# A change to a kernel

A Trainium2 kernel in Tile for eight cores. Each change is traced through the code before it is run; then its result is given, and at the end why.

## The inputs

From the reference program:

~~~python
kernel_name = 'mk_decoder_postln_d1_seqx_r8_94738b'
~~~

The reference program's inputs, by name, type and shape, before any split over the cores:

~~~text
x: bfloat16 [8, 256, 128]
ctx_1024: bfloat16 [8, 512, 128]
L0_attn_Wq: bfloat16 [128, 128]
L0_attn_bq: bfloat16 [128]
L0_attn_Wk: bfloat16 [128, 128]
L0_attn_bk: bfloat16 [128]
L0_attn_Wv: bfloat16 [128, 128]
L0_attn_bv: bfloat16 [128]
L0_attn_Wo: bfloat16 [128, 128]
L0_attn_bo: bfloat16 [128]
L0_xattn_Wq: bfloat16 [128, 128]
L0_xattn_bq: bfloat16 [128]
L0_xattn_Wk: bfloat16 [128, 128]
L0_xattn_bk: bfloat16 [128]
L0_xattn_Wv: bfloat16 [128, 128]
L0_xattn_bv: bfloat16 [128]
L0_xattn_Wo: bfloat16 [128, 128]
L0_xattn_bo: bfloat16 [128]
L0_ffn_router_w: bfloat16 [8, 128]
L0_ffn_gate_w: bfloat16 [8, 352, 128]
L0_ffn_up_w: bfloat16 [8, 352, 128]
L0_ffn_down_w: bfloat16 [8, 128, 352]
~~~

## The kernel

This version passes the check below.

~~~python
import numpy as np
import concourse.bass as bass
import concourse.tile as tile
from concourse import mybir
from concourse.libnrt import PhysicalAddress, get_dma_mask_from_physical, logical_to_physical_core_id
F32 = mybir.dt.float32
BF16 = mybir.dt.bfloat16
F16 = mybir.dt.float16
I32 = mybir.dt.int32
ACT = mybir.ActivationFunctionType
ALU = mybir.AluOpType
AX = mybir.AxisListType
ET = mybir.EngineType
GROUPS = [list(range(8))]
N_TOK = 256
N_CTX = 512
D = 128
H = 16
E = 8
NE = 8
FF = 352
SCALE = float(1.0 / np.sqrt(8.0))
SHIFT1 = -14.0
SHIFT2 = -5.0
EPS = 1e-5
MAGIC = 1594953841.7
RA = -2.2533051957380437
RB = 2.282518791203062
def input_shard_spec():
    ax = ("core_a", "core_b", "hbm")
    return {
        "x": (ax, None, None),
        "ctx_1024": (ax, None, None),
        "L0_ffn_gate_w": (ax, None, None),
        "L0_ffn_up_w": (ax, None, None),
        "L0_ffn_down_w": (ax, None, None),
    }
def kernel(tc, ins, outs):
    nc = tc.nc
    out = outs[0]
    with (
        tc.sbuf_pool(name="cst", bufs=1) as cst,
        tc.sbuf_pool(name="wrk", bufs=2) as wrk,
        tc.psum_pool(name="pmm", bufs=1) as pmm,
        tc.psum_pool(name="pav", bufs=1) as pav,
        tc.psum_pool(name="psc", bufs=3) as psc,
        tc.manual_schedule(engines={ET.PE, ET.Activation, ET.DVE}),
    ):
        def mm_tile(shape, dtype=F32, name="mm"):
            return pmm.tile(shape, dtype, tag="mm", name=name)
        def sc_tile(shape, dtype=F32, name="sc"):
            return psc.tile(shape, dtype, tag="sc", name=name)
        V, S, T, G = nc.vector, nc.scalar, nc.tensor, nc.gpsimd
        a = "L0_attn_"
        b = "L0_xattn_"
        def row(key):
            return ins[key][:].rearrange("(o d) -> o d", o=1)
        def col(key):
            return ins[key][:].rearrange("(p o) -> p o", o=1)
        def c(shape, dtype, name):
            return cst.tile(shape, dtype, name=name)
        x_sb = c([128, 2, D], BF16, "x_sb")
        nc.sync.dma_start(out=x_sb[:], in_=ins["x"][0].rearrange("(p t) d -> p t d", t=2))
        W = {}
        def load_w(eng, key, name):
            W[name] = c([D, D], BF16, name)
            eng.dma_start(out=W[name][:], in_=ins[key][:, :])
        load_w(nc.scalar, a + "Wk", "wk")
        bq_c = c([128, 1], BF16, "bq_c")
        nc.sync.dma_start(out=bq_c[:], in_=col(a + "bq"))
        load_w(nc.scalar, a + "Wq", "wq")
        rw_sb = c([NE, D], BF16, "rw_sb")
        nc.scalar.dma_start(out=rw_sb[:], in_=ins["L0_ffn_router_w"][:, :])
        load_w(nc.sync, a + "Wv", "wv")
        load_w(nc.sync, a + "Wo", "wo")
        ctx_sb = c([128, 4, D], BF16, "ctx_sb")
        nc.sync.dma_start(out=ctx_sb[:], in_=ins["ctx_1024"][0].rearrange("(p t) d -> p t d", t=4))
        load_w(nc.sync, b + "Wk", "wkx")
        load_w(nc.sync, b + "Wq", "wqx")
        load_w(nc.sync, b + "Wv", "wvx")
        S.preload_act_table_set("natural_log_exp_and_others")
        ones = c([128, 128], BF16, "ones")
        V.memset(ones[:], 1.0)
        idb = c([128, 128], BF16, "idb")
        G.memset(idb[:], 1.0)
        G.affine_select(out=idb[:], in_=idb[:], compare_op=ALU.is_equal, fill=0.0, base=0,
                        pattern=[[-1, 128]], channel_multiplier=1)
        ip = c([128, 1], I32, "ip")
        G.iota(ip[:], pattern=[[0, 1]], base=0, channel_multiplier=1)
        idf = c([128, 128], F32, "idf")
        bv_c = c([128, 1], BF16, "bv_c")
        G.dma_start(out=bv_c[:], in_=col(a + "bv"))
        bo_r = c([128, D], BF16, "bo_r")
        V.memset(bo_r[:], 0.0)
        G.dma_start(out=bo_r[0:1, :], in_=row(a + "bo"))
        bqx_r = c([1, D], BF16, "bqx_r")
        G.dma_start(out=bqx_r[:], in_=row(b + "bq"))
        bvx_r = c([128, D], BF16, "bvx_r")
        V.memset(bvx_r[:], 0.0)
        G.dma_start(out=bvx_r[0:1, :], in_=row(b + "bv"))
        rank8 = c([128, NE], F32, "rank8")
        G.iota(rank8[:], pattern=[[-1, NE]], base=NE, channel_multiplier=0, allow_small_or_imprecise_dtypes=True)
        wox = c([128, D], BF16, "wox")
        nc.sync.dma_start(out=wox[:], in_=ins[b + "Wo"][:, :])
        gu_n = c([128, 2, 3, D], BF16, "gu_n")
        dn_n = c([128, 384], BF16, "dn_n")
        V.memset(gu_n[:, :, 2, :], 0.0)
        V.memset(dn_n[:, 352:384], 0.0)
        for k, key in enumerate(("L0_ffn_gate_w", "L0_ffn_up_w")):
            nc.sync.dma_start(
                out=gu_n[:, k, 0:2, :], in_=ins[key][0, 0:256, :].rearrange("(c p) d -> p c d", p=128))
            nc.sync.dma_start(out=gu_n[0:96, k, 2, :], in_=ins[key][0, 256:352, :])
        nc.sync.dma_start(out=dn_n[:, 0:352], in_=ins["L0_ffn_down_w"][0])
        box_c = c([128, 1], BF16, "box_c")
        nc.sync.dma_start(out=box_c[:], in_=col(b + "bo"))
        eps_t = c([128, 1], F32, "eps_t")
        V.memset(eps_t[:], EPS)
        warm = mm_tile([128, 4, 128], name="warm")
        def warm_up(n):
            for i in range(n):
                T.matmul(warm[:, i % 4, :], lhsT=ones[:], rhs=ones[:], start=True, stop=True)
        warm_up(18)
        one0 = c([128, 128], BF16, "one0")
        V.memset(one0[:], 0.0)
        V.memset(one0[0:1, :], 1.0)
        v2 = c([128, 2, D + 1], F32, "v2")
        V.memset(v2[:, :, D:], 1.0)
        v_aug = c([128, 4, H, 32], F16, "v_aug")
        bq_pad = c([128, 4, 4, 4, E], BF16, "bq_pad")
        V.memset(bq_pad[:], 0.0)
        wq_rep = c([128, 4, 4, 4, E], BF16, "wq_rep")
        wk_rep = c([128, 4, 4, 4, E], BF16, "wk_rep")
        def gje(t):
            return t[:].rearrange("p (j g e) -> p g j e", g=4, j=4)
        for src, dst in ((W["wkx"], wk_rep), (W["wqx"], wq_rep)):
            for r in range(4):
                G.tensor_copy(out=dst[:, :, :, r, :], in_=gje(src))
        for r in range(4):
            G.tensor_copy(out=bq_pad[0:1, :, :, r, :], in_=gje(bqx_r))
        G.memset(v_aug[:].rearrange("p t h e -> p (t h e)").bitcast(F32),
                 float(np.array([0x3C003C00], dtype=np.uint32).view(np.float32)[0]))
        p = sc_tile([128, 256], BF16)
        for t in range(2):
            T.transpose(p[:, t * 128:(t + 1) * 128], x_sb[:, t, :], idb[:])
        warm_up(3)
        xT = c([128, 256], BF16, "xT")
        V.tensor_copy(out=xT[:], in_=p[:])
        bq_f = c([128, 1], F32, "bq_f")
        V.tensor_copy(out=bq_f[:], in_=bq_c[:])
        pk = sc_tile([128, 256], name="pk")
        T.matmul(pk[:], lhsT=W["wk"][:], rhs=xT[:], start=True, stop=True)
        pq = sc_tile([128, 256], name="pq")
        T.matmul(pq[:], lhsT=W["wq"][:], rhs=xT[:], start=True, stop=True)
        pv = sc_tile([128, 256], name="pv")
        T.matmul(pv[:], lhsT=W["wv"][:], rhs=xT[:], start=True, stop=True)
        warm_up(3)
        kT = c([128, 256], F32, "kT")
        S.activation(kT[:], pk[:], ACT.Copy)
        qT = c([128, 256], F32, "qT")
        V.tensor_scalar(out=qT[:, 0:128], in0=pq[:, 0:128], scalar1=bq_f[:], scalar2=SCALE, op0=ALU.add, op1=ALU.mult)
        bv_f = c([128, 1], F32, "bv_f")
        V.tensor_copy(out=bv_f[:], in_=bv_c[:])
        V.tensor_scalar(out=qT[:, 128:], in0=pq[:, 128:], scalar1=bq_f[:], scalar2=SCALE, op0=ALU.add, op1=ALU.mult)
        wo_f = c([128, 128], F32, "wo_f")
        V.tensor_copy(out=wo_f[:], in_=W["wo"][:])
        vT = c([128, 256], F32, "vT")
        S.activation(vT[:], pv[:], ACT.Identity, bias=bv_f[:])
        P1 = c([128, 2, 2, 128], F32, "P1")
        def self_scores(t):
            ss = sc_tile([128, 256], name="ss")
            for k in range(2):
                T.matmul(ss[:, k * 128:(k + 1) * 128], lhsT=kT[:, k * 128:(k + 1) * 128],
                         rhs=qT[:, t * 128:(t + 1) * 128], start=True, stop=True)
            return ss
        def self_exp(t, ss):
            S.activation(P1[:, t].rearrange("p a b -> p (a b)"), ss[:], ACT.Exp, bias=SHIFT1)
        ss0 = self_scores(0)
        self_exp(0, ss0)
        rb = c([D, D + NE], BF16, "rb")
        rwl = c([D, NE], BF16, "rwl")
        ra_f = c([128, D + NE], F32, "ra_f")
        box_bc = c([128, 128], BF16, "box_bc")
        woT = c([128, 128], BF16, "woT")
        rsum = c([NE, 1], F32, "rsum")
        rmean = c([NE, 1], F32, "rmean")
        rwc = c([NE, D], F32, "rwc")
        G.tensor_copy(out=rb[:, 0:D], in_=idb[:])
        G.tensor_copy(out=ra_f[:, 0:D], in_=wox[:])
        G.tensor_copy(out=box_bc[:], in_=box_c[:].to_broadcast([128, 128]))
        V.tensor_copy(out=idf[:], in_=idb[:])
        V.tensor_reduce(out=rsum[:], in_=rw_sb[:], axis=AX.X, op=ALU.add)
        V.tensor_scalar(out=rmean[:], in0=rsum[:], scalar1=1.0 / D, scalar2=None, op0=ALU.mult)
        V.tensor_scalar(out=rwc[:], in0=rw_sb[:], scalar1=rmean[:], scalar2=None, op0=ALU.subtract)
        pvp = [sc_tile([128, 128], name="pvp0"), sc_tile([128, 128], name="pvp1")]
        for t in range(2):
            T.matmul(pvp[t][:], lhsT=one0[:], rhs=bo_r[:], start=True, stop=False)
            T.matmul(pvp[t][:], lhsT=vT[:, t * 128:(t + 1) * 128], rhs=wo_f[:], start=False, stop=True)
        V.tensor_copy(out=v2[:, 0, 0:D], in_=pvp[0][:])
        S.activation(v2[:, 1, 0:D], pvp[1][:], ACT.Copy)
        pc = sc_tile([128, 512], BF16, name="pc")
        for t in range(4):
            T.transpose(pc[:, t * 128:(t + 1) * 128], ctx_sb[:, t, :], idb[:])
        cT = c([128, 512], BF16, "cT")
        S.activation(cT[:], pc[:], ACT.Copy)
        def self_out(t, po):
            for k in range(2):
                T.matmul(po[:], lhsT=P1[:, t, k, :], rhs=v2[:, k, :], start=(k == 0), stop=(k == 1))
        def ln_stats(z, name):
            st = wrk.tile([128, 6], F32, tag=name + "st", name=name + "st")
            V.bn_stats(out=st[:], in_=z)
            mv = wrk.tile([128, 2], F32, tag=name + "mv", name=name + "mv")
            V.bn_aggr(out=mv[:], in_=st[:])
            return mv
        def rstd_act(mv, name, eps):
            lnv = wrk.tile([128, 1], F32, tag=name + "ln", name=name + "ln")
            S.activation(lnv[:], mv[:, 1:2], ACT.Ln, bias=eps)
            rs = wrk.tile([128, 1], F32, tag=name + "rs", name=name + "rs")
            S.activation(rs[:], lnv[:], ACT.Exp, scale=-0.5)
            return rs
        def rstd_steps(v, name):
            y = wrk.tile([128, 1], F32, tag=name + "y", name=name + "y")
            V.tensor_scalar(out=y[:].bitcast(I32), in0=v[:].bitcast(I32), scalar1=-0.5, scalar2=MAGIC,
                            op0=ALU.mult, op1=ALU.add)
            yield y
            tt = wrk.tile([128, 1], F32, tag=name + "t", name=name + "t")
            V.scalar_tensor_tensor(out=tt[:], in0=y[:], scalar=v[:], in1=y[:], op0=ALU.mult, op1=ALU.mult)
            yield y
            u = wrk.tile([128, 1], F32, tag=name + "u", name=name + "u")
            V.scalar_tensor_tensor(out=u[:], in0=tt[:], scalar=RA, in1=tt[:], op0=ALU.add, op1=ALU.mult)
            yield y
            r = wrk.tile([128, 1], F32, tag=name + "r", name=name + "r")
            V.scalar_tensor_tensor(out=r[:], in0=u[:], scalar=RB, in1=y[:], op0=ALU.add, op1=ALU.mult)
            yield r
        def rstd_seed(mv, name):
            v = wrk.tile([128, 1], F32, tag=name + "v", name=name + "v")
            V.tensor_scalar(out=v[:], in0=mv[:, 1:2], scalar1=EPS, scalar2=None, op0=ALU.add)
            return v
        l1z, l1m, l1e, l1r = {}, {}, {}, {}
        def run(gen, n=99):
            for _ in range(n):
                if next(gen, "end") == "end":
                    break
        recs = c([128, 34], F32, "recs")
        lims = c([128, 2, 34], F32, "lims")
        G.memset(lims[:, 0, 0:32], 1.0 / 32768.0)
        G.memset(lims[:, 1, 0:32], 20.0)
        G.memset(lims[:, 0, 32:34], 1e-30)
        G.memset(lims[:, 1, 32:34], 1e20)
        def self_ln(t, po):
            z = wrk.tile([128, 128], F32, tag="z1", name="z1")
            V.scalar_tensor_tensor(out=z[:], in0=x_sb[:, t, :], scalar=po[:, D:D + 1], in1=po[:, 0:D],
                                   op0=ALU.mult, op1=ALU.add)
            l1z[t] = z
            yield
            s6 = wrk.tile([128, 6], F32, tag="l1st", name="l1st")
            V.bn_stats(out=s6[:], in_=z[:])
            epsd = recs[:, 32 + t:33 + t]
            V.tensor_scalar(out=epsd, in0=po[:, D:D + 1], scalar1=po[:, D:D + 1], scalar2=EPS,
                            op0=ALU.mult, op1=ALU.mult)
            l1e[t] = epsd
            yield
            mv = wrk.tile([128, 2], F32, tag="l1mv", name="l1mv")
            V.bn_aggr(out=mv[:], in_=s6[:])
            l1m[t] = mv
            yield
        def self_rstd(t):
            v = wrk.tile([128, 1], F32, tag="l1v", name="l1v")
            V.tensor_scalar(out=v[:], in0=l1m[t][:, 1:2], scalar1=l1e[t], scalar2=None, op0=ALU.add)
            yield
            for y in rstd_steps(v, "l1"):
                yield
            l1r[t] = y
        def x1_of(z, mv, rs):
            x1 = wrk.tile([128, 128], F32, tag="x1", name="x1")
            V.tensor_scalar(out=x1[:], in0=z[:], scalar1=mv[:, 0:1], scalar2=rs[:], op0=ALU.subtract, op1=ALU.mult)
            return x1
        x1T = [None, None]
        q_sb = [c([128, 4, 128], BF16, "q%d" % t) for t in range(2)]
        def x1_transposed(t, x1, alloc):
            p = alloc([128, 128])
            T.transpose(p[:], x1[:], idf[:])
            x1_split(t, p)
        def x1_split(t, p):
            xh = c([128, 128], BF16, "x1h%d" % t)
            xl = c([128, 128], BF16, "x1l%d" % t)
            V.tensor_copy(out=xh[:], in_=p[:])
            V.tensor_tensor(out=xl[:], in0=p[:], in1=xh[:], op=ALU.subtract)
            x1T[t] = (xh, xl)
        def q_proj(t, tile_, gs=range(4), first=0, parts=(0, 1, 2)):
            lhs = (bq_pad, wq_rep, wq_rep)
            rhs = (ones,) + x1T[t]
            for i in parts:
                for g in gs:
                    T.matmul(tile_[:, g, :], lhsT=lhs[i][:, g].rearrange("p j r e -> p (j r e)"), rhs=rhs[i][:],
                             start=(i == 0 and g == first), stop=(i == 2), skip_group_check=True)
        def q_split(t, tile_, gs, between=None, eng=None):
            qh = wrk.tile([128, 4, 128], BF16, tag="qh", name="qh")
            if eng is V:
                V.tensor_copy(out=qh[:, gs, :], in_=tile_[:, gs, :])
            else:
                S.activation(qh[:, gs, :], tile_[:, gs, :], ACT.Copy)
            if between is not None:
                run(between, 1)
            V.scalar_tensor_tensor(out=q_sb[t][:, gs, :], in0=qh[:, gs, :], scalar=nmask[:], in1=tile_[:, gs, :],
                                   op0=ALU.mult, op1=ALU.add)
        k_sb = [c([128, N_CTX], BF16, "k%d" % g) for g in range(4)]
        def k_mm(g, pk=None):
            if pk is None:
                pk = sc_tile([128, 512], name="pkx")
            T.matmul(pk[:], lhsT=wk_rep[:, g].rearrange("p j r e -> p (j r e)"), rhs=cT[:], start=True, stop=True)
            return pk
        def k_low(g, kh, pk, cs=slice(0, 512)):
            V.scalar_tensor_tensor(out=k_sb[g][:, cs], in0=kh[:, cs], scalar=nmaskk[:], in1=pk[:, cs],
                                   op0=ALU.mult, op1=ALU.add)
        pr = mm_tile([128, 128], name="pr")
        T.transpose(pr[:, 0:NE], rwc[:], idf[0:NE, 0:NE])
        po0 = pav.tile([128, D + 1], F32, tag="av", name="po0")
        self_out(0, po0)
        nmask = c([128, 1], F32, "nmask")
        nmaskk = c([128, 1], F32, "nmaskk")
        ipb = c([128, 1], I32, "ipb")
        ipk = c([128, 1], I32, "ipk")
        V.tensor_scalar(out=ipb[:], in0=ip[:], scalar1=16, scalar2=None, op0=ALU.bitwise_and)
        V.tensor_scalar(out=ipk[:], in0=ip[:], scalar1=8, scalar2=None, op0=ALU.bitwise_and)
        V.tensor_scalar(out=nmask[:], in0=ipb[:], scalar1=-1.0 / 16, scalar2=None, op0=ALU.mult)
        V.tensor_scalar(out=nmaskk[:], in0=ipk[:], scalar1=-1.0 / 8, scalar2=None, op0=ALU.mult)
        V.tensor_copy(out=rb[:, D:], in_=pr[:, 0:NE])
        pk0 = k_mm(0)
        ss1 = self_scores(1)
        V.tensor_tensor(out=rwl[:], in0=pr[:, 0:NE], in1=rb[:, D:], op=ALU.subtract)
        prw = mm_tile([128, 128], BF16, name="prw")
        T.transpose(prw[:], wox[:], idb[:])
        run(self_ln(0, po0))
        nlow = c([128, 128], BF16, "nlow")
        V.tensor_scalar(out=nlow[:], in0=idb[:], scalar1=nmaskk[:], scalar2=None, op0=ALU.mult)
        V.tensor_copy(out=woT[:], in_=prw[:])
        kh0 = wrk.tile([128, 512], BF16, tag="kh", name="kh")
        S.activation(kh0[:], pk0[:], ACT.Copy)
        rs0 = rstd_act(l1m[0], "l1", l1e[0])
        k_low(0, kh0, pk0, slice(0, 192))
        self_exp(1, ss1)
        x1 = x1_of(l1z[0], l1m[0], rs0)
        k_low(0, kh0, pk0, slice(192, 512))
        pk1 = pav.tile([128, 512], F32, tag="av", name="pk1")
        k_mm(1, pk1)
        prx = mm_tile([128, NE], name="prx")
        T.matmul(prx[:], lhsT=woT[:], rhs=rb[:, D:], start=True, stop=False)
        T.matmul(prx[:], lhsT=woT[:], rhs=rwl[:], start=False, stop=True)
        V.tensor_copy(out=ra_f[:, D:], in_=prx[:])
        p_x1 = sc_tile([128, 128], name="px1")
        pk2 = sc_tile([128, 512], name="pkx")
        pk3 = sc_tile([128, 512], name="pkx")
        kh1 = wrk.tile([128, 512], BF16, tag="kh", name="kh")
        S.activation(kh1[:], pk1[:], ACT.Copy)
        x1_transposed(0, x1, lambda shape: p_x1)
        k_mm(3, pk3)
        k_mm(2, pk2)
        kh3 = wrk.tile([128, 512], BF16, tag="kh", name="kh")
        S.activation(kh3[:], pk3[:], ACT.Copy)
        kh2 = wrk.tile([128, 512], BF16, tag="kh2", name="kh2")
        S.activation(kh2[:], pk2[:], ACT.Copy)
        k_low(1, kh1, pk1)
        pq0 = mm_tile([128, 4, 128], name="pq0")
        q_proj(0, pq0)
        T.matmul(pk2[:], lhsT=nlow[:], rhs=kh2[:], start=False, stop=True, skip_group_check=True)
        pvx = pav.tile([128, 4, 128], F32, tag="av", name="pvx")
        for t in range(4):
            T.matmul(pvx[:, t, :], lhsT=one0[:], rhs=bvx_r[:], start=True, stop=False)
            T.matmul(pvx[:, t, :], lhsT=cT[:, t * 128:(t + 1) * 128], rhs=W["wvx"][:], start=False, stop=True)
        k_low(3, kh3, pk3)
        q_split(0, pq0, slice(0, 1))
        S.activation(k_sb[2][:], pk2[:], ACT.Copy)
        S.activation(v_aug[:, :, :, 0:E], pvx[:].rearrange("p t (h e) -> p t h e", e=E), ACT.Copy)
        q_split(0, pq0, slice(1, 4), eng=V)
        av = [None, None]
        px = {}
        st = [{}, {}]
        def filler(t, g, n):
            if (t, g) not in px:
                px[t, g] = [sc_tile([128, 2, 4, 128], name="psx") for _ in range(2)]
            for i in range(n):
                T.matmul(px[t, g][0][:, 0, i % 4, :], lhsT=ones[:], rhs=ones[:], start=True, stop=True)
        def scores(t, g, mT=None):
            filler(t, g, 0)
            tiles = px[t, g]
            for kc in range(4):
                for j in range(4):
                    h = 4 * j + g
                    if mT is not None:
                        T.matmul(tiles[j // 2][:, j % 2, kc, :], lhsT=sel[:, h:h + 1].to_broadcast([128, 128]),
                                 rhs=mT[:], start=True, stop=False)
                    T.matmul(tiles[j // 2][:, j % 2, kc, :],
                             lhsT=k_sb[g][32 * j:32 * j + 32, kc * 128:(kc + 1) * 128],
                             rhs=q_sb[t][32 * j:32 * j + 32, g, :], start=mT is None, stop=True)
        def exps(t, g, i, bias=SHIFT2):
            P = wrk.tile([128, 2, 4, 128], F16, tag="Px", name="Px", bufs=6)
            S.activation(P[:], px[t, g][i][:], ACT.Exp, bias=bias, scale=SCALE)
            px[t, g][i] = P
        ov = [c([128, 4, 4, E], F32, "ov%d" % t) for t in range(2)]
        avp = {}
        def av_tile(shape, dtype=F32, name="av"):
            return pav.tile(shape, dtype, tag="av", name=name)
        def avs(t, g, alloc=av_tile):
            p = alloc([128, 128], name="avx")
            for kc in range(4):
                for j in range(4):
                    T.matmul(p[32 * j:32 * j + 32, :], lhsT=v_aug[:, kc, 4 * j + g, :],
                             rhs=px[t, g][j // 2][:, j % 2, kc, :], start=(kc == 0), stop=(kc == 3))
            avp[t, g] = p
        tqs = [c([128, 4, 4, 32], F32, "tq%d" % t) for t in range(2)]
        def tq(t, g):
            V.transpose(tqs[t][:, g].rearrange("p a b -> p (a b)"), avp[t, g][:])
        def norm(t, g0, g1):
            k = 16 * t + 4 * g0
            n = g1 - g0
            rec = recs[:, k:k + 4 * n].rearrange("p (g b o) -> p g b o", b=4, o=1)
            V.reciprocal(out=rec, in_=tqs[t][:, g0:g1, :, E:E + 1])
            yield
            V.tensor_tensor(out=ov[t][:, :, g0:g1, :].rearrange("p b g e -> p g b e"), in0=tqs[t][:, g0:g1, :, 0:E],
                            in1=rec.to_broadcast([128, n, 4, E]), op=ALU.mult)
            yield
        def o_T(t):
            st[t]["oT"] = c([128, 128], F32, "oT%d" % t)
            V.transpose(st[t]["oT"][:], ov[t][:].rearrange("p b g e -> p (b g e)"))
        wall = c([128, NE, 6 * 128], BF16, "wall")
        wv4 = wall[:].rearrange("p e (c i) -> p e c i", i=128)
        wall_d = c([128, NE, 384], BF16, "wall_d")
        wm = c([128, 9, 128], BF16, "wm")
        def spread(dst, src):
            with tc.collective(replica_groups=GROUPS, shared_outs=[dst[:]], sems=1) as cc:
                (recv,) = cc.sems
                inc = cc.remote_dma_broadcast_einops(
                    dst[:], src.rearrange("p a b -> p (a b)"), remote_sem=recv, repeat="R p f -> S p R f")
                cc.wait_inc(recv, inc, acquire=[dst[:]])
        def side_gu():
            pg = mm_tile([128, 6, 128], BF16, name="gT")
            for i in range(6):
                T.transpose(pg[:, i, :], gu_n[:, i // 3, i % 3, :], idb[:])
            yield
            V.tensor_copy(out=wm[:, 0:6, :], in_=pg[:])
            spread(wall, wm[:, 0:6, :])
            yield
        def side_dn():
            pd = av_tile([128, 3, 128], BF16, name="dT")
            for i in range(3):
                T.transpose(pd[:, i, :], dn_n[:, i * 128:(i + 1) * 128], idb[:])
            yield
            V.tensor_copy(out=wm[:, 6:9, :], in_=pd[:])
            spread(wall_d, wm[:, 6:9, :])
            yield
        def z_base(t, alloc):
            xh, xl = x1T[t]
            zz = alloc([128, D + NE], name="zz")
            lg = zz[:, D:]
            T.matmul(zz[:], lhsT=box_bc[:], rhs=rb[:], start=True, stop=False)
            T.matmul(zz[:], lhsT=xh[:], rhs=rb[:], start=False, stop=False)
            T.matmul(zz[:], lhsT=xl[:], rhs=rb[:], start=False, stop=False)
            T.matmul(lg, lhsT=box_bc[:], rhs=rwl[:], start=False, stop=False, skip_group_check=True)
            T.matmul(lg, lhsT=xh[:], rhs=rwl[:], start=False, stop=False, skip_group_check=True)
            st[t]["zz"], st[t]["lg"] = zz, lg
        def z_out(t):
            T.matmul(st[t]["zz"][:], lhsT=st[t]["oT"][:], rhs=ra_f[:], start=False, stop=True)
        def route(t):
            zz, lg = st[t]["zz"], st[t]["lg"]
            s6 = wrk.tile([128, 6], F32, tag="l2st", name="l2st")
            V.bn_stats(out=s6[:], in_=zz[:, 0:D])
            mx = wrk.tile([128, 1], F32, tag="mx", name="mx")
            V.tensor_reduce(out=mx[:], in_=lg, axis=AX.X, op=ALU.max)
            yield
            mv = wrk.tile([128, 2], F32, tag="l2mv", name="l2mv")
            V.bn_aggr(out=mv[:], in_=s6[:])
            cand = wrk.tile([128, NE], F32, tag="cand", name="cand")
            V.scalar_tensor_tensor(out=cand[:], in0=lg, scalar=mx[:], in1=rank8[:], op0=ALU.is_equal, op1=ALU.mult)
            yield
            v = rstd_seed(mv, "l2")
            mr = wrk.tile([128, 1], F32, tag="mr", name="mr")
            V.tensor_reduce(out=mr[:], in_=cand[:], axis=AX.X, op=ALU.max)
            yield
            steps = rstd_steps(v, "l2")
            next(steps)
            mask = c([128, NE], BF16, "mask%d" % t)
            V.tensor_scalar(out=mask[:], in0=cand[:], scalar1=mr[:], scalar2=None, op0=ALU.is_equal)
            st[t]["mask"] = mask
            yield
            for y in steps:
                yield
            x2b = c([128, 128], BF16, "x2b%d" % t)
            V.tensor_scalar(out=x2b[:], in0=zz[:, 0:D], scalar1=mv[:, 0:1], scalar2=y[:],
                            op0=ALU.subtract, op1=ALU.mult)
            st[t]["x2"] = x2b
            st[t]["xm"] = c([128, NE, 128], BF16, "xm%d" % t)
        def both(*gens):
            gens = list(gens)
            while gens:
                gens = [q for q in gens if next(q, "end") != "end"]
        def m_T(t, alloc):
            p = alloc([128, NE, 128], BF16, name="mT")
            for e in range(NE):
                T.transpose(p[:, e, :], st[t]["mask"][:, e:e + 1].to_broadcast([128, 128]), idb[:])
            st[t]["mp"] = p
        def x2_T(t, alloc):
            p = alloc([128, 128], BF16, name="x2T")
            T.transpose(p[:], st[t]["x2"][:], idb[:])
            st[t]["x2p"] = p
        def x2_copy(t):
            x2T = c([128, 128], BF16, "x2T%d" % t)
            V.tensor_copy(out=x2T[:], in_=st[t]["x2p"][:])
            st[t]["x2T"] = x2T
        def m_copy(t, i):
            if i == 0:
                st[t]["M"] = c([128, NE, 128], BF16, "M%d" % t)
            S.activation(st[t]["M"][:, 4 * i:4 * i + 4, :], st[t]["mp"][:, 4 * i:4 * i + 4, :], ACT.Copy)
        def xmask(t, i, m, x):
            V.tensor_tensor(out=st[t]["xm"][:, 4 * i:4 * i + 4, :], in0=st[t][m][:, 4 * i:4 * i + 4, :],
                            in1=st[t][x][:, None, :].to_broadcast([128, 4, 128]), op=ALU.mult)
        def gate_up(t, ci, k, tiles, es=range(NE)):
            if "gu" not in st[t]:
                st[t]["gu"] = {}
                st[t]["sg"] = c([128, 384], BF16, "sg%d" % t)
                st[t]["hh"] = c([128, 384], BF16, "hh%d" % t)
            if k == 0 and es[0] == 0:
                st[t]["gu"][ci] = tiles(ci)
            for e in es:
                T.matmul(st[t]["gu"][ci][:, k, :], lhsT=wv4[:, e, 3 * k + ci, :],
                         rhs=st[t]["xm"][:, e, :], start=(e == 0), stop=(e == NE - 1))
        def silu(t, ci):
            S.activation(st[t]["sg"][:, ci * 128:(ci + 1) * 128], st[t]["gu"][ci][:, 0, :], ACT.Silu)
        def hmul(t, ci):
            cs = slice(ci * 128, (ci + 1) * 128)
            V.tensor_tensor(out=st[t]["hh"][:, cs], in0=st[t]["sg"][:, cs], in1=st[t]["gu"][ci][:, 1, :], op=ALU.mult)
        def hmask(t, ci, i):
            if "hm" not in st[t]:
                st[t]["hm"] = c([128, 3, NE, 128], BF16, "hm%d" % t)
            h = st[t]["hh"][:, None, ci * 128:(ci + 1) * 128].to_broadcast([128, 4, 128])
            V.tensor_tensor(out=st[t]["hm"][:, ci, 4 * i:4 * i + 4, :], in0=st[t]["M"][:, 4 * i:4 * i + 4, :], in1=h,
                            op=ALU.mult)
        def y_start(t, alloc):
            if alloc is not None:
                st[t]["y"] = alloc([128, 128], name="y%d" % t)
            T.matmul(st[t]["y"][:], lhsT=st[t]["x2T"][:], rhs=idb[:], start=True, stop=False)
        def down(t, ci, i):
            for e in range(4 * i, 4 * i + 4):
                T.matmul(st[t]["y"][:], lhsT=st[t]["hm"][:, ci, e, :], rhs=wall_d[:, e, ci * 128:(ci + 1) * 128],
                         start=False, stop=(ci == 2 and e == NE - 1))
        mine = c([128, 2, 128], BF16, "mine")
        every = c([128, 8, 2, 128], BF16, "every")
        def ln3(t):
            z3 = st[t]["y"]
            s6 = wrk.tile([128, 6], F32, tag="l3st", name="l3st")
            V.bn_stats(out=s6[:], in_=z3[:])
            yield
            mv = wrk.tile([128, 2], F32, tag="l3mv", name="l3mv")
            V.bn_aggr(out=mv[:], in_=s6[:])
            yield
            v = rstd_seed(mv, "l3")
            yield
            for y in rstd_steps(v, "l3"):
                yield
            V.tensor_scalar(out=mine[:, t, :], in0=z3[:], scalar1=mv[:, 0:1], scalar2=y[:], op0=ALU.subtract, op1=ALU.mult)
            yield
        flag = c([1, 1], I32, "flag")
        def check1():
            cl = wrk.tile([128, 34], F32, tag="cl", name="cl")
            V.tensor_tensor(out=cl[:], in0=recs[:], in1=lims[:, 0, :], op=ALU.max)
            yield
            V.tensor_tensor(out=cl[:], in0=cl[:], in1=lims[:, 1, :], op=ALU.min)
            yield
            ne = wrk.tile([128, 34], F32, tag="ne", name="ne")
            V.tensor_tensor(out=ne[:], in0=cl[:], in1=recs[:], op=ALU.not_equal)
            yield
            bad = c([128, 1], BF16, "bad")
            V.tensor_reduce(out=bad[:], in_=ne[:], axis=AX.X, op=ALU.max)
            st[0]["bad"] = bad
            yield
        def check2():
            p = av_tile([1, 1], name="pbad")
            T.matmul(p[:], lhsT=st[0]["bad"][:], rhs=ones[:, 0:1], start=True, stop=True)
            return p
        sel = c([128, H], BF16, "sel")
        G.tensor_tensor(out=sel[:], in0=idb[:, 0:H], in1=idb[:, H:2 * H], op=ALU.add)
        def again():
            S.preload_act_table_set("natural_log_exp_and_others")
            for t in range(2):
                y = st[t]["y"]
                st[t].clear()
                st[t]["y"] = y
            for t in range(2):
                ps = sc_tile([128, 256])
                T.matmul(ps[:], lhsT=qT[:, t * 128:(t + 1) * 128], rhs=kT[:], start=True, stop=True)
                mx = wrk.tile([128, 1], F32, tag="fmx", name="fmx")
                V.tensor_reduce(out=mx[:], in_=ps[:], axis=AX.X, op=ALU.max)
                nm = wrk.tile([128, 1], F32, tag="fnm", name="fnm")
                V.tensor_scalar(out=nm[:], in0=mx[:], scalar1=-1.0, scalar2=None, op0=ALU.mult)
                P = wrk.tile([128, 256], F32, tag="fP", name="fP")
                S.activation(P[:], ps[:], ACT.Exp, bias=nm[:])
                pt = sc_tile([128, 2, 128])
                for k in range(2):
                    T.transpose(pt[:, k, :], P[:, k * 128:(k + 1) * 128], idf[:])
                V.tensor_copy(out=P1[:, t], in_=pt[:])
                po = sc_tile([128, D + 1])
                self_out(t, po)
                run(self_ln(t, po))
                run(self_rstd(t))
                x1_transposed(t, x1_of(l1z[t], l1m[t], l1r[t]), sc_tile)
                pq = sc_tile([128, 4, 128])
                q_proj(t, pq)
                q_split(t, pq, slice(0, 4), eng=V)
            for t in range(2):
                mx = wrk.tile([128, H], F32, tag="fmh", name="fmh")
                for g in range(4):
                    for j in range(4):
                        ps = sc_tile([128, N_CTX])
                        T.matmul(ps[:], lhsT=q_sb[t][32 * j:32 * j + 32, g, :], rhs=k_sb[g][32 * j:32 * j + 32, :],
                                 start=True, stop=True)
                        h = 4 * j + g
                        V.tensor_reduce(out=mx[:, h:h + 1], in_=ps[:], axis=AX.X, op=ALU.max)
                nm = wrk.tile([128, 128], BF16, tag="fnh", name="fnh")
                V.memset(nm[:], 0.0)
                V.tensor_scalar(out=nm[:, 0:H], in0=mx[:], scalar1=-1.0, scalar2=None, op0=ALU.mult)
                V.scalar_tensor_tensor(out=nm[:, H:2 * H], in0=mx[:], scalar=-1.0, in1=nm[:, 0:H],
                                       op0=ALU.mult, op1=ALU.subtract)
                pt = sc_tile([128, 128], BF16)
                T.transpose(pt[:], nm[:], idb[:])
                mT = wrk.tile([128, 128], BF16, tag="fmT", name="fmT")
                V.tensor_copy(out=mT[:], in_=pt[:])
                px.clear()
                for g in range(4):
                    scores(t, g, mT)
                    for i in range(2):
                        exps(t, g, i, bias=0.0)
                    avs(t, g, sc_tile)
                    tq(t, g)
                run(norm(t, 0, 4))
                o_T(t)
                z_base(t, sc_tile)
                z_out(t)
                run(route(t))
                m_T(t, sc_tile)
                m_copy(t, 0)
                m_copy(t, 1)
                x2_T(t, sc_tile)
                xmask(t, 0, "M", "x2p")
                xmask(t, 1, "M", "x2p")
                x2_copy(t)
            S.preload_act_table_set("silu_and_others")
            for t in range(2):
                for ci in range(3):
                    gate_up(t, ci, 0, gu_tile)
                    gate_up(t, ci, 1, gu_tile)
                    silu(t, ci)
                    hmul(t, ci)
                    hmask(t, ci, 0)
                    hmask(t, ci, 1)
            for t in range(2):
                y_start(t, None)
                for ci in range(3):
                    down(t, ci, 0)
                    down(t, ci, 1)
        def gu_tile(ci):
            return sc_tile([128, 2, 128], name="gu")
        scores(0, 0)
        exps(0, 0, 0)
        exps(0, 0, 1)
        filler(0, 1, 8)
        po1 = mm_tile([128, D + 1], name="po1")
        self_out(1, po1)
        scores(0, 1)
        run(self_ln(1, po1))
        avs(0, 0)
        sg = side_gu()
        run(sg, 1)
        filler(0, 2, 4)
        sr = self_rstd(1)
        run(sr, 1)
        tq(0, 0)
        run(sr)
        exps(0, 1, 0)
        exps(0, 1, 1)
        x1 = x1_of(l1z[1], l1m[1], l1r[1])
        run(sg)
        scores(0, 2)
        p_x1 = av_tile([128, 128], name="px1")
        T.transpose(p_x1[:], x1[:], idf[:])
        x1_split(1, p_x1)
        exps(0, 2, 0)
        exps(0, 2, 1)
        filler(0, 3, 5)
        pq1 = mm_tile([128, 4, 128], name="pq1")
        q_proj(1, pq1, parts=(0,))
        scores(0, 3)
        q_proj(1, pq1, parts=(1, 2))
        q_split(1, pq1, slice(0, 1), eng=V)
        avs(0, 1)
        tq(0, 1)
        q_split(1, pq1, slice(1, 4), eng=V)
        exps(0, 3, 0)
        exps(0, 3, 1)
        scores(1, 0)
        avs(0, 2)
        tq(0, 2)
        exps(1, 0, 0)
        exps(1, 0, 1)
        filler(1, 1, 5)
        avs(0, 3)
        scores(1, 1)
        tq(0, 3)
        run(norm(0, 0, 4))
        o_T(0)
        z_base(0, mm_tile)
        sd = side_dn()
        run(sd, 1)
        z_out(0)
        run(sd)
        exps(1, 1, 0)
        exps(1, 1, 1)
        scores(1, 2)
        avs(1, 0)
        r0 = route(0)
        run(r0, 3)
        tq(1, 0)
        run(r0, 2)
        avs(1, 1)
        exps(1, 2, 0)
        exps(1, 2, 1)
        filler(1, 3, 4)
        scores(1, 3)
        run(r0)
        tq(1, 1)
        x2_T(0, mm_tile)
        m_T(0, sc_tile)
        x2_copy(0)
        avs(1, 2)
        xmask(0, 0, "mp", "x2T")
        tq(1, 2)
        xmask(0, 1, "mp", "x2T")
        z_base(1, mm_tile)
        gate_up(0, 0, 0, gu_tile, range(0, 4))
        run(norm(1, 0, 3))
        exps(1, 3, 0)
        exps(1, 3, 1)
        S.preload_act_table_set("silu_and_others")
        avs(1, 3)
        tq(1, 3)
        run(norm(1, 3, 4))
        o_T(1)
        gate_up(0, 0, 0, gu_tile, range(4, 8))
        gate_up(0, 0, 1, gu_tile)
        silu(0, 0)
        hmul(0, 0)
        m_copy(0, 0)
        m_copy(0, 1)
        gate_up(0, 1, 0, gu_tile)
        z_out(1)
        hmask(0, 0, 0)
        gate_up(0, 1, 1, gu_tile)
        silu(0, 1)
        gate_up(0, 2, 0, gu_tile)
        r1 = route(1)
        run(r1, 4)
        m_T(1, av_tile)
        m_copy(1, 0)
        m_copy(1, 1)
        gate_up(0, 2, 1, gu_tile)
        hmul(0, 1)
        run(r1)
        x2_T(1, mm_tile)
        silu(0, 2)
        hmask(0, 0, 1)
        y_start(0, sc_tile)
        down(0, 0, 0)
        down(0, 0, 1)
        xmask(1, 0, "M", "x2p")
        xmask(1, 1, "M", "x2p")
        x2_copy(1)
        hmul(0, 2)
        ch = check1()
        hmask(0, 1, 0)
        run(ch, 1)
        hmask(0, 1, 1)
        run(ch, 1)
        hmask(0, 2, 0)
        run(ch, 1)
        gate_up(1, 0, 0, gu_tile)
        gate_up(1, 0, 1, gu_tile)
        silu(1, 0)
        hmul(1, 0)
        run(ch, 1)
        hmask(0, 2, 1)
        hmask(1, 0, 0)
        hmask(1, 0, 1)
        gate_up(1, 1, 0, gu_tile)
        gate_up(1, 1, 1, gu_tile)
        silu(1, 1)
        p_bad = check2()
        V.tensor_copy(out=flag[:], in_=p_bad[:])
        down(0, 1, 0)
        down(0, 1, 1)
        hmul(1, 1)
        hmask(1, 1, 0)
        hmask(1, 1, 1)
        gate_up(1, 2, 0, lambda ci: mm_tile([128, 2, 128], name="gu"))
        gate_up(1, 2, 1, None)
        silu(1, 2)
        down(0, 2, 0)
        down(0, 2, 1)
        y_start(1, av_tile)
        hmul(1, 2)
        hmask(1, 2, 0)
        hmask(1, 2, 1)
        down(1, 0, 0)
        down(1, 0, 1)
        down(1, 1, 0)
        down(1, 1, 1)
        down(1, 2, 0)
        down(1, 2, 1)
        rv = nc.values_load(flag[:], engines=(ET.PE, ET.Activation, ET.DVE), min_val=0, max_val=128)
        with tc.If(rv != 0, preferred_fallthrough_block=False):
            again()
        both(ln3(1), ln3(0))
        NODE0 = {r: logical_to_physical_core_id(r, 0) for r in range(8)}
        total = sum(bin(get_dma_mask_from_physical(NODE0[r], NODE0[0])).count("1") for r in range(8))
        with tc.collective(replica_groups=GROUPS, shared_outs=[every[:]], sems=1) as cc:
            for arm in tc.SwitchCoreId([ET.Pool, ET.SP]):
                rank = arm.logical % 8
                dst = logical_to_physical_core_id(arm.logical - rank, arm.node_id_4)
                pa = PhysicalAddress.from_phys(dst, node_id=arm.node_id_4)
                cc.remote_dma(every[:, rank], mine[:], remote_sem=cc.sems[0], pid=pa.pnc, routing_id=pa.rid,
                              dma_engine_mask=get_dma_mask_from_physical(arm.pa.phys, dst))
                if rank == 0:
                    cc.wait_inc(cc.sems[0], total, acquire=[every[:]])
                    nc.sync.dma_start(out=out[:, :, :].rearrange("b (p t) d -> p b t d", t=2), in_=every[:])
~~~

## The check

Each version is built for the chip and then run in the instruction-level simulator with its race detector on. The run must end, and the outputs must be finite and agree with the reference within bounds. A version can fail by a data race, a semaphore race, a deadlock, NaN or inf, wrong values, a read of memory that it has not written, or a refusal by the build. The simulator fills memory that was never written with NaN and refuses most reads of bytes that still belong to an earlier tile. Tile gives a tile its slot at its first write; tiles of one tag take their slots in the order in which the code first writes them, while other ready work may be reordered; a deadlock over slots is found when the kernel is built. The race detector takes semaphore waits and drains, with what follows from them, as order. Queue order serves between TensorE's matmuls and transposes, except in the row-tile case below; on another engine it does not order a compute instruction's write after an earlier compute instruction's read, whatever the distance. It also counts as data races, when nothing orders them, two engines on one PSUM bank and 32-partition quadrant, reads included; two matmuls from different row tiles of one tiling mode into one bank and quadrant; and two Pool instructions in which different Q7 cores both read or both write the same 16 partitions, the cores being counted from each operand's start partition. A wait on an engine's compute instruction covers its earlier compute instructions. Most reads of SBUF or PSUM bytes last written under another tensor's name are refused, padding included.

## Change 1, to the kernel above

~~~diff
--- before.py
+++ after.py
@@ -48,8 +48,11 @@
     ):
         def mm_tile(shape, dtype=F32, name="mm"):
             return pmm.tile(shape, dtype, tag="mm", name=name)
-        def sc_tile(shape, dtype=F32, name="sc"):
-            return psc.tile(shape, dtype, tag="sc", name=name)
+        turn = [0]
+        def sc_tile(shape, dtype=F32, name="sc", slot=None):
+            k = turn[0] % 3 if slot is None else slot
+            turn[0] = k + 1
+            return psc.tile(shape, dtype, tag="sc%d" % k, name=name, bufs=1)
         V, S, T, G = nc.vector, nc.scalar, nc.tensor, nc.gpsimd
         a = "L0_attn_"
         b = "L0_xattn_"
@@ -380,11 +383,11 @@
                 px[t, g] = [sc_tile([128, 2, 4, 128], name="psx") for _ in range(2)]
             for i in range(n):
                 T.matmul(px[t, g][0][:, 0, i % 4, :], lhsT=ones[:], rhs=ones[:], start=True, stop=True)
-        def scores(t, g, mT=None):
+        def scores(t, g, mT=None, js=range(4)):
             filler(t, g, 0)
             tiles = px[t, g]
             for kc in range(4):
-                for j in range(4):
+                for j in js:
                     h = 4 * j + g
                     if mT is not None:
                         T.matmul(tiles[j // 2][:, j % 2, kc, :], lhsT=sel[:, h:h + 1].to_broadcast([128, 128]),
@@ -656,8 +659,8 @@
                 for ci in range(3):
                     down(t, ci, 0)
                     down(t, ci, 1)
-        def gu_tile(ci):
-            return sc_tile([128, 2, 128], name="gu")
+        def gu_tile(ci, slot=None):
+            return sc_tile([128, 2, 128], name="gu", slot=slot)
         scores(0, 0)
         exps(0, 0, 0)
         exps(0, 0, 1)
@@ -719,22 +722,25 @@
         run(r0, 3)
         tq(1, 0)
         run(r0, 2)
+        px[1, 3] = [sc_tile([128, 2, 4, 128], name="psx")]
+        first13 = turn[0] % 3
+        scores(1, 3, js=(0, 1))
         avs(1, 1)
         exps(1, 2, 0)
         exps(1, 2, 1)
-        filler(1, 3, 4)
-        scores(1, 3)
+        m_T(0, lambda shape, dtype, name: sc_tile(shape, dtype, name, slot=first13))
         run(r0)
         tq(1, 1)
         x2_T(0, mm_tile)
-        m_T(0, sc_tile)
+        px[1, 3].append(sc_tile([128, 2, 4, 128], name="psx", slot=(first13 + 1) % 3))
+        scores(1, 3, js=(2, 3))
         x2_copy(0)
         avs(1, 2)
         xmask(0, 0, "mp", "x2T")
+        xmask(0, 1, "mp", "x2T")
         tq(1, 2)
-        xmask(0, 1, "mp", "x2T")
+        gate_up(0, 0, 0, lambda ci: gu_tile(ci, (first13 + 2) % 3))
         z_base(1, mm_tile)
-        gate_up(0, 0, 0, gu_tile, range(0, 4))
         run(norm(1, 0, 3))
         exps(1, 3, 0)
         exps(1, 3, 1)
@@ -743,13 +749,12 @@
         tq(1, 3)
         run(norm(1, 3, 4))
         o_T(1)
-        gate_up(0, 0, 0, gu_tile, range(4, 8))
         gate_up(0, 0, 1, gu_tile)
         silu(0, 0)
         hmul(0, 0)
         m_copy(0, 0)
         m_copy(0, 1)
-        gate_up(0, 1, 0, gu_tile)
+        gate_up(0, 1, 0, lambda ci: gu_tile(ci, (first13 + 1) % 3))
         z_out(1)
         hmask(0, 0, 0)
         gate_up(0, 1, 1, gu_tile)
@@ -766,7 +771,7 @@
         x2_T(1, mm_tile)
         silu(0, 2)
         hmask(0, 0, 1)
-        y_start(0, sc_tile)
+        y_start(0, lambda shape, name: sc_tile(shape, name=name, slot=first13))
         down(0, 0, 0)
         down(0, 0, 1)
         xmask(1, 0, "M", "x2p")
~~~

### Trace

1. Hunks in diff order.
 - `sc_tile`: the single tag "sc" with three buffers becomes tags "sc0", "sc1", "sc2" with `bufs=1`. The tag is picked by a Python counter `turn` or by a `slot` argument.
 - `scores`: gains `js`, the heads walked.
 - `gu_tile`: gains `slot`.
 - Main sequence: `px[1, 3]` is built in two steps, `first13` is read from `turn`, `scores(1, 3)` is split, and `m_T(0)` moves before `run(r0)`. `xmask(0, 1)` moves before `tq(1, 2)`, and `gate_up(0, 0, 0)` becomes whole, before `z_base(1)`.
 - The second half of `gate_up(0, 0, 0)` goes, and `gate_up(0, 1, 0)` takes slot `(first13 + 1) % 3`.
 - `y_start(0)` takes slot `first13`.

2. Space. The largest "sc" tile is `[128, 2, 4, 128]` F32, 4096 bytes, which is two banks. Three tags of one buffer make six banks. "mm" has at most 2048 bytes, one bank, and "av" one bank. That is 8 banks of 8, the same as before, and each psx tile has its own pair.

3. Does the fixed rotation meet a tile still in use early on? By call order:
 - `p` 0, `pk` 1, `pq` 2, `pv` 0 (`xT` copy of `p` is earlier), `ss0` 1 (after `kT`), `pvp` 2 and 0 (after `qT`, `vT`).
 - `pc` 1 (after `self_exp(0, ss0)`), `pk0` 2, `ss1` 0, `px1` 1 (after `cT`), `pk2` 2 (after both `k_low(0...)`), `pk3` 0 (after `self_exp(1, ss1)`).
 
 Every last read stands before the next write in the code, so no engine's order is turned against itself. `turn` is then 1.

4. Score tiles.
 - `px[0,0]` takes 1, 2; `px[0,1]` 0, 1; `px[0,2]` 2, 0; `px[0,3]` 1, 2; `px[1,0]` 0, 1; `px[1,1]` 2, 0; `px[1,2]` 1, 2.
 - Middle trip: `filler(0, 2, 4)` writes only tile 0, in slot 2, freed by `exps(0, 0, 1)`. `scores(0, 2)` writes slot 0 only after `exps(0, 1, 0)` in the code.
 - Last trip: `scores(1, 2)` needs slot 1 from `exps(1, 0, 1)` and slot 2 from `exps(1, 1, 0)`, both earlier. `turn` is 3.

5. The split `scores(1, 3)`. `px[1, 3] = [sc_tile(...)]` takes 3 % 3 = 0 and sets `turn` to 1, so `first13` is 1. That is the slot of `px[1,2][0]`, not of `px[1,3][0]`. Is it wrong? Slot 0 held `px[1,1][1]`, read by `exps(1, 1, 1)`. `js=(0, 1)` indexes `tiles[0]` only, and `filler(..., 0)` finds the key and allocates nothing. `m_T(0)` goes to slot 1 after `exps(1, 2, 0)`, and the appended tile goes to slot 2 after `exps(1, 2, 1)`. `js=(2, 3)` indexes `tiles[1]`, present by then. The name fits its uses.

6. `m_T(0)` now precedes `run(r0)`. Is the mask written? `run(r0, 3)` reaches the third yield, and `run(r0, 2)` executes the `mask` line with `st[t]["mask"] = mask` and one rsqrt step. So the mask exists. The lambda `shape, dtype, name` matches `alloc([128, NE, 128], BF16, name="mT")`. `x2_T(0)` stays after `run(r0)`, where `x2b` is written.

7. `gate_up(0, 0, 0)` in slot (1+2) % 3 = 0. Its occupant `px[1,3][0]` is read by `exps(1, 3, 0)`, which stands later in the code. Is this a cycle? TensorE waits for ScalarE. ScalarE's `exps(1, 3, 0)` needs `scores(1, 3, js=(0, 1))`, earlier on TensorE, and a `Px` slot freed by `avs(1, 0)`, also earlier. Nothing between on ScalarE needs a later matmul, so the wait ends. `xm` is complete, since both `xmask(0, ...)` lines precede. Its default `es` has `es[0] == 0`, so `st[0]["gu"][0]` is made. The `k=1` group begins after the `k=0` group has ended; by the Trainium skill's page on PSUM its first matmul clears bits, not data, so column block 0 survives.

8. Remaining main-path tiles.
 - `gate_up(0, 1, 0)` takes slot 2 after `exps(1, 3, 1)`; `turn` 3.
 - `gate_up(0, 2, 0)` takes slot 0 after `silu(0, 0)` and `hmul(0, 0)`; `turn` 1.
 - `y_start(0)` takes slot 1 after the xmasks and both `m_copy(0, ...)`; `turn` 2.
 - `gate_up(1, 0, 0)` takes 2 after `hmul(0, 1)`; `turn` 3.
 - `gate_up(1, 1, 0)` takes 0 after `hmul(0, 2)`; `turn` 1.
 - `gate_up(1, 2, 0)` uses "mm", and `y_start(1)` uses "av".
 
 Slot 1 thus holds `y0` alone, and no main-path call returns to it.

9. How long does `y0` live? `both(ln3(1), ln3(0))` stands after the `tc.If` and reads `st[0]["y"]`. Inside the branch, `again()` keeps it with `y = st[t]["y"]`, and `y_start(t, None)` and `down` write it again near the end. One tile object therefore spans the whole branch.

10. What does `again()` allocate? The diff leaves its body as it was, but its `sc_tile` calls now follow the counter. On entry `turn` is 1. The first call, `ps = sc_tile([128, 256])` for t=0, gets 1 % 3 = 1: tag "sc1", one buffer, held by `y0`. Its matmul on TensorE needs `y0` released. That release needs `T.matmul(st[t]["y"][:], ...)` and `down`, later in the same TensorE sequence, which `manual_schedule` keeps in code order, and then `ln3(0)` beyond the branch. So `ps` can never get a slot.

11. Could the branch not being taken save it? The branch is built either way, and its instructions need slots at build time. Before the change, `y0` held one of three interchangeable buffers and the branch turned over the other two: `px` pairs needed two, and the free pool skipped `y0`. The private tags remove that freedom. Later calls in `again()` also return to tag 1 (`pt` 2, `po` 0, `px1` 1), so the conflict is not confined to one line.

12. Weighing: the main path closes, its tightest place being the wait in step 7. The slot wait inside `again()` is certain on every schedule and data set, because the tag has one buffer and its holder is used later on the same engine. The forecast is a deadlock over slots, found when the kernel is built.

Verdict before the run: it deadlocks (chance of passing: 4 in 100).

### Result

The version deadlocked.

~~~text
concourse.bass_interp.DeadlockException: Deadlock detected!
Tile sc_1128 (needed by I-1129, InstMatmult from kernel.py::592) is waiting for a slot of tag 'sc1' of pool 'psc' (bufs=1); all of that tag's slots are held by y0_977.
If the tiles on a line above must be live at the same time, raise bufs= for their tag or give some of them another tag.
Core 0, ins I-1131, InstTensorReduce from kernel.py::594 deadlocked waiting for instruction I-1129, InstMatmult from kernel.py::592 to complete in instruction I-1131
Core 0, ins I-1133, InstTensorScalarPtr from kernel.py::596 deadlocked waiting for instruction I-1131, InstTensorReduce from kernel.py::594 to complete in instruction I-1133
Core 0, ins I-1135, InstActivation from kernel.py::598 deadlocked waiting for instruction I-1131, InstTensorReduce from kernel.py::594 to complete in instruction I-1135
Core 0, ins I-1135, InstActivation from kernel.py::598 deadlocked waiting for instruction I-1133, InstTensorScalarPtr from kernel.py::596 to complete in instruction I-1135
Core 0, ins I-1137, InstMatmult from kernel.py::601 deadlocked waiting for instruction I-1135, InstActivation from kernel.py::598 to complete in instruction I-1137
Core 0, ins I-1137, InstMatmult from kernel.py::601 deadlocked waiting for instruction I-1129, InstMatmult from kernel.py::592 to start in instruction I-1137
Core 0, ins I-1138, InstMatmult from kernel.py::601 deadlocked waiting for instruction I-1135, InstActivation from kernel.py::598 to complete in instruction I-1138
Core 0, ins I-1138, InstMatmult from kernel.py::601 deadlocked waiting for instruction I-1137, InstMatmult from kernel.py::601 to start in instruction I-1138
Core 0, ins I-1139, InstTensorCopy from kernel.py::602 deadlocked waiting for instruction I-1137, InstMatmult from kernel.py::601 to complete in instruction I-1139
Core 0, ins I-1139, InstTensorCopy from kernel.py::602 deadlo
~~~

## Trying a fix

Step 10 found it: sc_1128, written by I-1129, is the first `ps` of `again()`; y0_977 holds the only 'sc1' buffer. The message is cut, but its printed waits follow from I-1129. The rotation inside `again()` must skip slot `first13`, also for its later calls.

~~~diff
--- before.py
+++ after.py
@@ -50,6 +50,9 @@
             return pmm.tile(shape, dtype, tag="mm", name=name)
         turn = [0]
+        kept = []
         def sc_tile(shape, dtype=F32, name="sc", slot=None):
             k = turn[0] % 3 if slot is None else slot
+            if k in kept:
+                k = (k + 1) % 3
             turn[0] = k + 1
             return psc.tile(shape, dtype, tag="sc%d" % k, name=name, bufs=1)
@@ -583,4 +586,5 @@
         G.tensor_tensor(out=sel[:], in0=idb[:, 0:H], in1=idb[:, H:2 * H], op=ALU.add)
         def again():
+            kept.append(first13)
             S.preload_act_table_set("natural_log_exp_and_others")
             for t in range(2):
~~~

Entering with `turn` 1, `again()` now alternates slots 2 and 0, so `y0` keeps slot 1. Each `px` pair takes both, and `avs` reuses the first after its `exps`. `zz` holds 0 while `route` reads it, `mp` takes 2, and `x2p` takes 0 afterwards. Each last read precedes the next write in the code. Space stays at eight banks. The remaining risk is a race or wrong value in the reordered main path, hidden by the build failure. Chance of passing: 88 in 100.

The patched version passed the check.

The pass confirms that the build now finds slots for every tile, in `again()` and on the reordered main path. It does not show that the branch was taken on the drawn inputs, and the patched version was not run on a chip. The patch cures the fault and keeps the whole change. Inside the branch two slots circulate, as before the change. The main-path slots are untouched.

## Why change 1 failed

The deciding rule comes from the message and from the check's account of slots: a tile whose tag has all its slots held waits, and a wait that cannot end is found when the kernel is built. Before the change one tag "sc" with three interchangeable buffers protected these lines: `y0` held one, and the branch cycled the other two.

On a chip. The build stops while the instructions are being ordered, so no program exists and nothing reaches a chip.

The trace in hindsight. The forecast was right, for the right cause. Step 10 decided it, resting on step 9's lifetime for `y0` and on the counter kept in step 8. The recounted slots in steps 3, 4, 5 and 8 hold, as do the two-bank size of a score tile and the `Px` slot freed by `avs(1, 0)`.

Step 6 miscounts in "one rsqrt step": `run(r0, 2)` runs two pieces of `rstd_steps`, the seed by `next(steps)` and then the `tt` step. The mask is still written, so its conclusion stands.

The first result settles that the branch needs its slots when the kernel is built, whether or not it is taken. Step 7's wait is supported by the pass of the patched version.

To carry over. When a shared PSUM tag is split into single-buffer tags picked by a counter, carry the counter through every later caller, rarely taken branches included, and check that no tile's first write waits for a slot whose release itself depends on that write, as when the holder's later uses follow it on the same in-order engine. A slot whose holder is still to be read is safe when that read can finish without the new write, as in step 7.
